# A change to a kernel

A Trainium2 kernel in raw Bass. Each change is traced through the code before it is run; then its result is given, and at the end why.

## The inputs

The reference program's inputs, by name, type and shape:

~~~text
L0_attn_x: float32 [4, 1024, 128]
L0_attn_Wq: float32 [128, 512]
L0_attn_Wkv: float32 [128, 1024]
L0_attn_Wout: float32 [512, 128]
L0_attn_lambda_q1: float32 [32]
L0_attn_lambda_k1: float32 [32]
L0_attn_lambda_q2: float32 [32]
L0_attn_lambda_k2: float32 [32]
L0_attn_gamma: float32 [64]
L0_ffn_sim_matrix: float32 [128, 16]
L0_ffn_gates: float32 [16]
L0_ffn_q_proj: float32 [16, 128, 64]
L0_ffn_k_proj: float32 [16, 128, 64]
L0_ffn_v_proj: float32 [16, 128, 64]
L0_ffn_o_proj: float32 [16, 64, 128]
~~~

## The kernel

This version passes the check below. Parts that the changes do not touch are left out, as marked.

~~~python
import math
from contextlib import ExitStack
import numpy as np
import concourse.bass as bass
from concourse import mybir
F32 = mybir.dt.float32
F16 = mybir.dt.float16
BF16 = mybir.dt.bfloat16
U32 = mybir.dt.uint32
ALU = mybir.AluOpType
ACT = mybir.ActivationFunctionType
AX = mybir.AxisListType
P = 128
B, T, C = 4, 1024, 128
NT = T // P
H, D = 8, 32
DV = 2 * D
G = H // 2
STEPS = B * G
UNITS = 16
ITERS = STEPS // 2
SLOTS = 2 * UNITS
HALF = T // 2
# ... lines 24 to 26 left out
LN_EPS = 1e-5
# ... lines 28 to 46 left out
E, DE = 16, 64
MASKED = -1e30
GATE_LEAST = 1e-12
WSCALE = 64.0
# ... lines 51 to 61 stand in the diff
SPLIT_PRODUCTS = ((0, 0), (0, 1), (1, 0))
def unit_of(s):
# ... lines 64 to 68 left out
    half, rest = divmod(s - lag, 8)
# ... lines 70 to 88 left out
def block_kernel(nc, x, wq, wkv, wout, lq1, lk1, lq2, lk2, gamma, sim, gates, eq, ek, ev, eo, out):
    ctx = ExitStack()
    with ctx:
# ... lines 92 to 96 left out
        def sem(name):
            return ctx.enter_context(nc.semaphore(name))
        resid = sb("resid", [P, B * NT, C])
# ... lines 100 to 109 left out
        sgate = sb("sgate", [P, E])
        small = sb("small", [P, 8, E])
        iota = sb("iota", [P, E])
        ones = sb("ones", [P, P])
        identb = sb("identb", [P, P], BF16)
        identh = sb("identh", [P, P], F16)
# ... lines 116 to 122 stand in the diff
        gs = sb("gs", [P, 8, B * NT])
        part1 = ExitStack()
        stack_of["memory"] = part1
        xg = sb("xg", [P, 2, T])
        wg = sb("wg", [P, 2, 3, P])
        split = sb("split", [P, 4, T], F16)
# ... lines 129 to 150 left out
        trans_ps = ps("trans_ps", [P, 2, 512])
# ... lines 152 to 161 left out
        rw_all = sb("rw_all", [P, B * NT, E])
        top8 = sb("top8", [P, B * NT, 8])
        top8i = sb("top8i", [P, B * NT, 8], U32)
        top2f = sb("top2f", [P, B * NT, 2])
# ... lines 166 to 174 left out
        gl = sb("gl", [P, 8, B * NT, E])
# ... lines 176 to 181 left out
        t_ps = ps("t_ps", [P, 2, 512])
        s2_ps = ps("s2_ps", [P, T])
        qkv_ps = ps("qkv_ps", [P, 512])
        qk_ps = ps("qk_ps", [P, 1024], F16)
        o2_ps = ps("o2_ps", [P, 512])
        y_ps = ps("y_ps", [P, 512])
# ... lines 188 to 195 left out
        high_ok = {"q": sem("q_high_ok"), "k": sem("k_high_ok")}
        low_ok = {"q": sem("q_low_ok"), "k": sem("k_low_ok")}
        v_ok, scaled_P, scaled_A = sem("v_ok"), sem("scaled_P"), sem("scaled_A")
        score_ok, max_ok, exp_ok, rec_ok, c_ok, mix_ok = (sem(n) for n in ("score_ok", "max_ok", "exp_ok", "rec_ok", "c_ok", "mix_ok"))
        trans_ok, pv_ok, attnT_ok = (sem(n) for n in ("trans_ok", "pv_ok", "attnT_ok"))
        probT_ok = (sem("probT_ok_0"), sem("probT_ok_1"))
        rows_ok, attn_copied, stat_ok, root_A, root_P, root_seen, root_V, norm_P = (
            sem(n) for n in ("rows_ok", "attn_copied", "stat_ok", "root_A", "root_P", "root_seen", "root_V", "norm_P"))
        cols_ok, attn_nT_ok, out_ok, resid_ok = (sem(n) for n in ("cols_ok", "attn_nT_ok", "out_ok", "resid_ok"))
        rms_least_ok = sem("rms_least_ok")
        experts_in = sem("experts_in")
# ... lines 207 to 215 stand in the diff
            "xs", "xs_hi", "xs_lo", "qkv", "hi", "lo", "kv_read", "kv_first", "qkt_ps", "qkt", "s", "max", "exp",
            "pT_ps", "pT_A", "pT_V", "pv", "rec", "mx", "mT_ps", "mT_hi", "mT_lo", "y", "y_done"))
# ... lines 218 to 228 stand in the diff
        def misc_free(eng, s, it, first, last):
            kind, which = misc_fill_before(s, first, last)
            if kind in PARTS:
                read(eng, kind, 2 * it + which)
            elif kind == "ln":
# ... lines 234 to 254 left out
        def _(sp):
# ... lines 256 to 282 left out
            def stack(kind, par, j, scored=None):
                halves, tiles = 2 * (j + 1), None if scored is None else 2 * scored
# ... lines 285 to 341 left out
        def _(pool):
# ... lines 343 to 360 left out
            def tokens(ap):
                return ap.unsqueeze(2).to_broadcast([P, NT, C])
            def tiles(ap):
                return ap.rearrange("p (t c) -> p t c", t=NT)
# ... lines 365 to 381 left out
            def root(h):
# ... lines 383 to 389 left out
                pool.tensor_scalar(u, u, -0.5 * RMS_SHIFT ** 1.5, 1.5 * RMS_SHIFT ** 0.5, ALU.mult, ALU.add).then_inc(root_P, 1)
# ... lines 391 to 393 left out
                pool.tensor_tensor(u, t, eps, ALU.add).then_inc(root_P, 1)
            def norm(h):
                pool.wait_ge(root_V, h + 1)
# ... lines 397 to 417 stand in the diff
                        norm(h - 2)
            for h in range(2):
# ... lines 420 to 422 left out
            def weights_low(n):
                e0, e1 = W_PARTS[n]
                pool.wait_ge(w_hi, n + 1)
# ... lines 426 to 462 stand in the diff
            pe.wait_ge(c2_v, 1)
            pe.wait_ge(iota_ok, 1)
            pe.matmul(misc_ps[:, 0:E], ones[:, :], small[:, 0, :], start=True, stop=True).then_inc(c2_p, 1)
            pe.wait_ge(ln_v, 10)
            for t in range(NT):
                mm = pe.transpose(trans_ps[:, t // 4, t % 4 * P:(t % 4 + 1) * P], xn[0][:, t * P:(t + 1) * P], ident[:, :])
# ... lines 469 to 590 left out
            def project(h):
                pe.wait_ge(attn_nT_ok, h + 1)
                for t in range(4):
# ... lines 594 to 602 stand in the diff
                        mm.then_inc(g_T, 1)
            def gate_logits(b):
# ... lines 605 to 610 stand in the diff
                                       simn_split[:, w_part, :], start=k == 0, stop=k == 2)
                mm.then_inc(g_lg, 1)
            for bank in range(2):
                pe.wait_ge(probT_ok[bank], 8 * HALVES)
            pe.wait_ge(attnT_ok, HALVES - 1)
# ... lines 616 to 618 left out
            pe.wait_ge(resid_ok, HALVES - 2)
# ... lines 620 to 625 left out
            pe.wait_ge(attn_copied, 2 * (HALVES - 1))
            columns(HALVES - 2)
            last_values(6)
            last_values(7)
# ... lines 630 to 650 stand in the diff
            def tiles2(it, first, last):
                for t in range(NT + PART2_LAG if last else NT):
# ... lines 653 to 655 left out
                    def bank_read(bank, before):
# ... lines 657 to 662 left out
                    def experts(group):
# ... lines 664 to 671 left out
                        if m == 0 and group != 1:
                            pe.wait_ge(w_lo, max(group, 1))
                        for e in range(4 * group, 4 * group + 4):
                            for n, (x_part, w_part) in enumerate(SPLIT_PRODUCTS):
                                mm = pe.matmul(qkv_ps[:, 0:3 * DE], xsT[:, t % X_BUFS, x_part, e, :], ew_split[:, w_part, e, :],
                                               start=e == 0 and n == 0, stop=e == E - 1 and n == 2)
                        if group == 3:
                            mm.then_inc(qkv_ok, 1)
                    def p_transposes(bank):
                        v = (t - 2) % NT
                        if not live(2):
# ... lines 683 to 690 stand in the diff
                        for kb in range(4 * bank, min(v, 4 * bank + 3) + 1):
                            mm = pe.transpose(t_ps[:, bank, kb % 4 * P:(kb % 4 + 1) * P],
                                              p2[:, v % 2, kb * P:(kb + 1) * P], ident[:, :])
                        mm.then_inc(pT_ps, 2 if v < 4 else 1)
# ... lines 695 to 702 stand in the diff
                        bank_read(bank, ("p", "y of m - 1"))
                        for g in range(4):
                            e = 8 * bank + 2 * g
                            mm = pe.transpose(t_ps[:, bank, g * P:(g + 1) * P],
# ... lines 707 to 770 left out
        def _(act):
# ... lines 772 to 774 left out
            def rsqrt_seed(y, l, v, ready, n, done_sem, k):
                act.wait_ge(ready, n)
                act.activation(l, v, ACT.Ln).then_inc(done_sem, 1)
                act.wait_ge(done_sem, k + 1)
                act.activation(y, l, ACT.Exp, scale=-0.5).then_inc(done_sem, 1)
# ... lines 780 to 807 left out
            for b in range(1, B):
                act.wait_ge(ln_centred, b)
                act.activation(xsq[b], xc[b], ACT.Square).then_inc(ln_sq, 1)
            act.wait_ge(ln_v, 14)
# ... lines 812 to 823 stand in the diff
            def weights_high(n):
                e0, e1 = W_PARTS[n]
                act.wait_ge(w_scaled, min(n, 1) + 1)
                act.activation(ew_split[:, 0, e0:e1, :], ew[:, e0:e1, :], ACT.Copy).then_inc(w_hi, 1)
            def slots(it, first, last):
                end = LAST_SLOTS if last else SLOTS
                for s in range(end):
                    n = SLOTS * it + s
                    def softmax(sub):
# ... lines 833 to 837 left out
                        act.activation(prob2[:, n % 4, :] if sub else prob1[:, n % PROBS, :], score_ps[:, sub, :], ACT.Exp,
                                       bias=negmax[:, s % 2, sub:sub + 1],
                                       accum_out=sums[:, s // 8, sub, s % 8:s % 8 + 1]).then_inc(exp_ok, 1)
# ... lines 841 to 862 left out
                    if half is not None:
# ... lines 864 to 870 left out
                        act.activation(tl[:, 2, :], tl[:, 1, :], ACT.Exp, scale=-0.5).then_inc(root_A, 1)
                    if s < SLOTS:
                        softmax(1)
                    if n >= 1 and s <= SLOTS and ((n - 1) % 8 in ACT_SCALES or n - 1 == LAST_UNIT):
                        act.wait_ge(c_ok, n)
                        r = (n - 1) % PROBS
                        act.activation(prob2[:, (n - 1) % 4, :], prob2[:, (n - 1) % 4, :], ACT.Copy, scale=ccol[:, r:r + 1]).then_inc(scaled_A, 1)
                    half = half_at(s, COPY_LAG, first, last)
                    if half is not None:
                        act.wait_ge(pv_ok, 8 * (4 * it + half + 1))
# ... lines 881 to 896 stand in the diff
            slots(ITERS - 1, False, True)
            def gate_high(b):
                if b >= 2:
                    act.wait_ge(g_lg, b - 1)
                for half in range(2):
                    act.wait_ge(g_T, 2 * b + half + 1)
                    act.activation(x2T[:, b % 2, 0, half * HALF:(half + 1) * HALF], gate_ps(b, half), ACT.Copy).then_inc(g_A, 1)
            def gate_exp(b):
                cols = slice(b * NT, (b + 1) * NT)
                act.wait_ge(g_ein, b + 1)
                act.activation(gl[:, 6, cols, :], gl[:, 7, cols, :], ACT.Exp).then_inc(g_exp, 1)
            def rows_copies(h, src):
                act.wait_ge(rows_ok, h + 1)
                act.wait_ge(norm_P, h)
                act.activation(attn[:, :, :, :].rearrange("p t h d -> p (t h d)"), src, ACT.Copy).then_inc(attn_copied, 1)
                act.activation(attn_sq[:, :, :, :].rearrange("p t h d -> p (t h d)"), src, ACT.Square,
                               scale=DV ** -0.5).then_inc(attn_copied, 1)
            def root_seed(h):
                act.wait_ge(root_P, 5 * h)
                act.activation(tl[:, 5, :], sums[:, h % 4, 0, :], ACT.Copy, scale=RMS_EPS).then_inc(root_A, 1)
                act.wait_ge(stat_ok, h + 1)
                act.activation(tl[:, 1, :], tl[:, 0, :], ACT.Ln, bias=rms_least[:, :], scale=RMS_SHIFT).then_inc(root_A, 1)
                act.wait_ge(root_A, 3 * h + 2)
                act.activation(tl[:, 2, :], tl[:, 1, :], ACT.Exp, scale=-0.5).then_inc(root_A, 1)
# ... lines 921 to 923 left out
                act.activation(attn_nT[:, :, :].rearrange("p t q -> p (t q)"), misc_ps[:, :], ACT.Copy).then_inc(attn_nT_ok, 1)
# ... lines 925 to 967 stand in the diff
                    def live(lag):
                        return not (first and t < lag) and not (last and t - lag >= NT)
# ... lines 970 to 977 stand in the diff
                        if not (first and t == 1):
# ... lines 979 to 989 left out
                    if live(1):
# ... lines 991 to 996 left out
                        act.activation(p2[:, v % 2, 0:keys], s2_ps[:, 0:keys], ACT.Exp, bias=nm2[:, v % 2:v % 2 + 1],
                                       accum_out=sum2[:, v % 2:v % 2 + 1]).then_inc(exp2, 1)
# ... lines 999 to 1005 left out
                    if live(0):
# ... lines 1007 to 1015 left out
                        act.activation(qs[:, t % 2, 1, :].rearrange("p (n d) -> p n d", n=2),
                                       qkv_ps[:, DE:2 * DE].unsqueeze(1).to_broadcast([P, 2, DE]), ACT.Copy,
                                       scale=1.0 / WSCALE).then_inc(hi2, 1)
# ... lines 1019 to 1028 left out
        def _(dve):
# ... lines 1030 to 1036 left out
            def tiles(ap):
                return ap.rearrange("p (t c) -> p t c", t=NT)
            def tokens(ap):
                return ap.unsqueeze(2).to_broadcast([P, NT, C])
            links = {}
            def link(ins, sm):
                links[sm.name] = links.get(sm.name, 0) + 1
                ins.then_inc(sm, 1)
                dve.wait_ge(sm, links[sm.name])
            def polished(y, v, t, u, sm, done=None):
                link(dve.tensor_tensor(t, v, y, ALU.mult), sm)
                link(dve.tensor_tensor(t, t, y, ALU.mult), sm)
                link(dve.tensor_scalar(t, t, -0.5, 1.5, ALU.mult, ALU.add), sm)
                link(dve.tensor_tensor(u, t, y, ALU.mult), done or sm)
# ... lines 1051 to 1088 left out
            def proj_low(part, j, src):
                kind, half = part[0], int(part[1])
                dve.wait_ge(high_ok[kind], 2 * j + half + 1)
                cols = slice(half * HALF, (half + 1) * HALF)
# ... lines 1093 to 1108 left out
            dve.tensor_scalar(lam[:, 5:6], lam[:, 4:5], LAMBDA_INIT, None, ALU.subtract).then_inc(lam_ok, 1)
            dve.wait_ge(lam_ok, 1)
            for b in range(1, B):
                dve.wait_ge(ln_sq, b + 1)
                dve.tensor_reduce(stat[:, 0, b * NT:(b + 1) * NT], tiles(xsq[b]), AX.X, ALU.add).then_inc(ln_v, 1)
            dve.wait_ge(ln_v, 13)
            dve.tensor_scalar(stat[:, 2, NT:], stat[:, 0, NT:], 1.0 / C, LN_EPS, ALU.mult, ALU.add).then_inc(ln_v, 1)
            dve.wait_ge(ln_y, 4)
            newton(stat[:, 4, NT:], stat[:, 2, NT:], stat[:, 5, NT:], stat[:, 6, NT:], ln_v, 14)
            dve.tensor_tensor(stat[:, 7, NT:], stat[:, 4, NT:], stat[:, 6, NT:], ALU.mult).then_inc(ln_scale, 1)
            def rows(x, b):
# ... lines 1120 to 1147 stand in the diff
                r = LAST_UNIT % PROBS
                dve.tensor_tensor(prob1[:, r, :], prob1[:, r, :], prob2[:, LAST_UNIT % 4, :], ALU.add).then_inc(mix_ok, 1)
            def last_stat(h):
                dve.wait_ge(attn_copied, 2 * (h + 1))
                dve.wait_ge(root_P, 5 * h)
                dve.tensor_reduce(tl[:, 0, :].rearrange("p (h t) -> p h t", h=2),
                                  attn_sq[:, :, :, :].rearrange("p t h d -> p h t d"), AX.X, ALU.add).then_inc(stat_ok, 1)
# ... lines 1155 to 1163 left out
            def slots(it, first, last):
                end = LAST_SLOTS if last else SLOTS
                for s in range(end):
# ... lines 1167 to 1192 left out
                    if half is not None:
# ... lines 1194 to 1196 left out
                        rows = resid[:, bass.ds(tile0, 4), :]
                        dve.tensor_tensor(rows, rows, misc_ps[:, :].rearrange("p (t c) -> p t c", t=4),
                                          ALU.add).then_inc(resid_ok, 1)
                    if s + 1 < SLOTS or not last:
                        row_max(n + 1, s + 1, 0)
                    if last and s == SLOTS + 2:
                        last_mix()
                    copy_probT(dve, dve.tensor_copy, s, n, it, 1, first, last)
                    half = half_at(s, STAT_LAG, first, last)
                    if half is not None:
# ... lines 1207 to 1218 stand in the diff
            slots(ITERS - 1, False, True)
            def gate_low(b):
                for half in range(2):
                    dve.wait_ge(g_A, 2 * b + half + 1)
                    cols = slice(half * HALF, (half + 1) * HALF)
                    dve.tensor_tensor(x2T[:, b % 2, 1, cols], gate_ps(b, half), x2T[:, b % 2, 0, cols],
                                      ALU.subtract).then_inc(g_V, 1)
            def per_token(ap):
                return ap.unsqueeze(2).to_broadcast([P, NT, E])
# ... lines 1228 to 1242 stand in the diff
                lg = rows(gl[:, 0, :, :], b)
                best = rows(top8, b)[:, :, 0:1].rearrange("p t a -> p (t a)")
                two, idx = rows(top2f, b), rows(top8i, b)
                link(dve.tensor_scalar(per_tile(1, b), best, 0.0, None, ALU.max), g_v)
# ... lines 1247 to 1259 stand in the diff
            def gate_weights(b):
                dve.wait_ge(g_exp, b + 1)
                link(dve.tensor_tensor(rows(gl[:, 1, :, :], b), rows(gl[:, 6, :, :], b), rows(gl[:, 5, :, :], b), ALU.mult), g_v)
                link(dve.tensor_reduce(per_tile(0, b), rows(gl[:, 1, :, :], b), AX.X, ALU.add), g_v)
                link(dve.reciprocal(per_tile(1, b), per_tile(0, b)), g_v)
                link(dve.tensor_tensor(rows(rw_all, b), rows(gl[:, 1, :, :], b), per_token(per_tile(1, b)), ALU.mult), rw_ok)
            def x_low(m, r):
# ... lines 1267 to 1322 stand in the diff
                    def live(lag):
                        return not (first and t < lag) and not (last and t - lag >= NT)
# ... lines 1325 to 1360 left out
                    if live(3):
                        for bank in range(2):
                            dve.wait_ge(mT_hi, 2 * (m - 3) + bank + 1)
                            dve.tensor_tensor(mxT[:, 1, 4 * bank:4 * bank + 4, :],
                                              t_ps[:, bank, :].rearrange("p (g q) -> p g q", g=4),
                                              mxT[:, 0, 4 * bank:4 * bank + 4, :], ALU.subtract).then_inc(mT_lo, 1)
                    if live(0):
                        dve.wait_ge(hi2, 2 * (m + 1))
                        dve.wait_ge(kv_read, m + 1)
                        dve.scalar_tensor_tensor(out=qs[:, t % 2, 0, DE:2 * DE], in0=qkv_ps[:, 0:DE], scalar=DE ** -0.5 / WSCALE,
                                                 in1=qs[:, t % 2, 0, 0:DE], op0=ALU.mult, op1=ALU.subtract).then_inc(lo2, 1)
                        dve.scalar_tensor_tensor(out=qs[:, t % 2, 2, :].rearrange("p (n d) -> p n d", n=2),
# ... lines 1373 to 1379 stand in the diff
            tiles2(B - 1, False, True)
_INS = ["L0_attn_x", "L0_attn_Wq", "L0_attn_Wkv", "L0_attn_Wout", "L0_attn_lambda_q1", "L0_attn_lambda_k1",
# ... lines 1382 to 1396 left out
~~~

## The check

Each version is built for the chip and then run in the instruction-level simulator with its race detector on. The run must end, and the outputs must be finite and agree with the reference within bounds. A version can fail by a data race, a semaphore race, a deadlock, NaN or inf, wrong values, a read of memory that it has not written, or a refusal by the build. The simulator fills memory that was never written with NaN and refuses most reads of bytes that still belong to an earlier tile. The race detector takes semaphore waits and drains, with what follows from them, as order. Queue order serves between TensorE's matmuls and transposes, except in the row-tile case below; on another engine it does not order a compute instruction's write after an earlier compute instruction's read, whatever the distance. It also counts as data races, when nothing orders them, two engines on one PSUM bank and 32-partition quadrant, reads included; two matmuls from different row tiles of one tiling mode into one bank and quadrant; and two Pool instructions in which different Q7 cores both read or both write the same 16 partitions, the cores being counted from each operand's start partition. A wait on an engine's compute instruction covers its earlier compute instructions. Most reads of SBUF or PSUM bytes last written under another tensor's name are refused, padding included.

## Change 1, to the kernel above

~~~diff
--- before.py
+++ after.py
@@ -51,11 +51,14 @@
 PART2_LAG = 4
 X_AHEAD = 2
 X_BUFS = 4
-SUM_SLOTS = {3: 0, 11: 1, 19: 2}
+SUM_SLOTS = {(ITERS - 2, 8): 0, (ITERS - 2, 16): 1, (ITERS - 2, 24): 2}
+SQUARE_SLOTS = {(ITERS - 2, 12): (0, 3), (ITERS - 2, 20): (3, 6), (ITERS - 2, 24): (6, 7), (ITERS - 2, 28): (7, 10),
+                (ITERS - 1, 4): (10, 13), (ITERS - 1, 12): (13, 16), (ITERS - 1, 16): (16, 17), (ITERS - 1, 20): (17, 20),
+                (ITERS - 1, 24): (20, 21), (ITERS - 1, 28): (21, 24)}
 LAST_SLOTS = SLOTS + TRANS_LAG
 LAST_UNIT = STEPS * UNITS - 1
 HALVES = 2 * STEPS
-TOPS = 2 * NT + 3
+GROUPS = (slice(0, 3 * NT), slice(3 * NT, 4 * NT))
 RSQ_SHIFT = 2.0 ** 30
 RSQ_LEAST = 2.0 ** -64
 RMS_SHIFT = 2.0 ** 16
@@ -116,7 +119,6 @@
         causal = sb("causal", [P, P], BF16)
         prob1 = sb("prob1", [P, PROBS, T])
         prob2 = sb("prob2", [P, 4, T])
-        x2sq = [prob1[:, k, :] for k in (1, 2, 4, 4)]
         attnT_last = prob2[:, 2, 0:HALF]
         xs_split = prob1[:, 0:4, :].bitcast(F16).rearrange("p (r n) (e c) -> p r n e c", r=2, c=C)
         x2n = xnT.rearrange("p (t c) -> p t c", c=C)
@@ -207,9 +209,9 @@
         const2_in, iota_ok, mask_ok = sem("const2_in"), sem("iota_ok"), sem("mask_ok")
         g_top, w_scaled, w_hi, w_lo = sem("g_top"), sem("w_scaled"), sem("w_hi"), sem("w_lo")
         c2_v, c2_a, c2_p = sem("c2_v"), sem("c2_a"), sem("c2_p")
-        g_sum, g_mean, g_c, g_sq, g_ss, g_var, g_y, g_scale, g_nrm, g_n, g_T, g_A, g_V, g_lg, g_v, g_seen, g_ein, g_exp, rw_ok = (
-            sem("g_" + n) for n in ("sum", "mean", "centred", "sq", "ss", "var", "y", "scale", "norm_in", "normed",
-                                    "T", "A", "V", "lg", "v", "seen", "exp_in", "exp", "rw"))
+        g_sum, g_mean, g_sq, g_var, g_y, g_scale, g_nrm, g_n, g_T, g_A, g_V, g_lg, g_v, g_pool, g_seen, g_sub, g_root, g_ein, g_exp, g_kept, g_rec, rw_ok = (
+            sem("g_" + n) for n in ("sum", "mean", "sq", "var", "y", "scale", "norm_in", "normed",
+                                    "T", "A", "V", "lg", "v", "pool", "seen", "logit", "root", "exp_in", "exp", "kept", "rec", "rw"))
         xT_in = [sem(f"p2_xT_in{n}") for n in range(X_BUFS)]
         (xs_ok, xs_hi, xs_lo, qkv_ok, hi2, lo2, kv_read, kv_first_ok, qkt_ps, qkt_ok, s2_ok, max2, exp2, pT_ps,
          pT_A, pT_V, pv2, rec2_ok, mx_ok, mT_ps, mT_hi, mT_lo, y_ok, y_done) = (sem("p2_" + n) for n in (
@@ -218,11 +220,15 @@
         stored = [sem("stored0"), sem("stored1")]
         C2V = 12
         def gate_ps(b, half):
-            if b < 3:
+            if b in (0, 2):
                 return t_ps[:, half, :]
+            if b == 1:
+                return s2_ps[:, half * 512:(half + 1) * 512]
             return (y_ps[:, :], s2_ps[:, 512:1024])[half]
         def logits_ps(b):
-            return (qkv_ps, y_ps, t_ps[:, 1, :], s2_ps[:, 512:1024])[b][:, 0:NT * E]
+            return (qkv_ps[:, :] if b < 3 else s2_ps[:, 512:1024])[:, 0:NT * E]
+        def tops(b):
+            return b * 2 * NT + 3 * (b > 0)
         W_PARTS = ((0, 8), (8, 12), (12, 16))
         def act_scaled(units):
             return sum(n % 8 in ACT_SCALES or n == LAST_UNIT for n in range(units))
@@ -397,21 +403,10 @@
                 pool.tensor_tensor(attn_n[:, :, :, :], attn[:, :, :, :],
                                    tl[:, 6, :].rearrange("p (h t) -> p t h", h=2).unsqueeze(3).to_broadcast([P, 4, 2, DV]),
                                    ALU.mult).then_inc(norm_P, 1)
-            def rows(x, b):
-                return x[:, b * NT:(b + 1) * NT, :]
-            def centre(b):
-                pool.wait_ge(g_mean, b + 1)
-                pool.tensor_tensor(rows(x2n, b), rows(resid, b), tokens(gs[:, 1, b * NT:(b + 1) * NT]), ALU.add).then_inc(g_c, 1)
-            def scale(b):
-                pool.wait_ge(g_scale, b + 1)
-                pool.wait_ge(g_c, b + 1)
-                pool.tensor_tensor(rows(x2n, b), rows(x2n, b), tokens(gs[:, 0, b * NT:(b + 1) * NT]), ALU.mult).then_inc(g_n, 1)
             def units(h, tail):
                 for u in range(8):
                     if 8 * h + u < LAST_UNIT:
                         mix(8 * h + u, (8 * h + u) % PROBS)
-                    if h == HALVES - 1 and u in (0, 2):
-                        centre(u // 2)
                     if tail and u == ROOT_AFTER:
                         root(h - 2)
                     if tail and u == NORM_AFTER:
@@ -426,37 +421,125 @@
                 pool.tensor_tensor(ew_split[:, 1, e0:e1, :], ew[:, e0:e1, :], ew_split[:, 0, e0:e1, :], ALU.subtract).then_inc(w_lo, 1)
             def scale_by_experts(m):
                 if m % NT == 0:
-                    pool.wait_ge(g_n, m // NT + 1)
+                    pool.wait_ge(g_n, m + NT)
                     pool.wait_ge(rw_ok, m // NT + 1)
-                if m:
-                    pool.wait_ge(xs_lo, m)
+                if m >= 2:
+                    pool.wait_ge(xs_lo, m - 1)
                 pool.tensor_tensor(xs[:, m % 2, :, :], x2n[:, bass.ds(m, 1), :].to_broadcast([P, E, C]),
                                    rw_all[:, bass.ds(m, 1), :].rearrange("p a e -> p e a").to_broadcast([P, E, C]),
                                    ALU.mult).then_inc(xs_ok, 1)
-            scale(0)
-            pool.wait_ge(g_nrm, 1)
+            pool_links = {}
+            def link(ins, sm=g_pool):
+                pool_links[sm.name] = pool_links.get(sm.name, 0) + 1
+                ins.then_inc(sm, 1)
+                pool.wait_ge(sm, pool_links[sm.name])
+            def rows(x, b):
+                return x[:, b * NT:(b + 1) * NT]
+            def per_token(ap):
+                return ap.unsqueeze(2).to_broadcast([P, NT, E])
+            late = GROUPS[1]
+            def polished(k_out, done):
+                y, v, t = gs[:, 4, late], gs[:, 2, late], gs[:, 5, late]
+                link(pool.tensor_tensor(t, v, y, ALU.mult))
+                link(pool.tensor_tensor(t, t, y, ALU.mult))
+                link(pool.tensor_scalar(t, t, -0.5, 1.5, ALU.mult, ALU.add))
+                pool.tensor_tensor(gs[:, k_out, late], t, y, ALU.mult).then_inc(done, 1)
+            def ln2_mean():
+                pool.wait_ge(g_sum, B)
+                pool.tensor_scalar(gs[:, 1, late], gs[:, 0, late], -1.0 / C, 1.0, ALU.mult, ALU.mult).then_inc(g_mean, 1)
+            def ln2_variance():
+                pool.wait_ge(g_sq, B * NT)
+                pool.tensor_scalar(gs[:, 2, late], gs[:, 7, late], 1.0 / C, LN_EPS, ALU.mult, ALU.add).then_inc(g_var, 1)
+            def ln2_root():
+                pool.wait_ge(g_var, 2)
+                pool.wait_ge(g_y, 6)
+                polished(0, g_scale)
+                pool.wait_ge(g_scale, 2)
+                link(pool.tensor_tensor(gs[:, 5, late], gs[:, 0, late], gs[:, 0, late], ALU.mult))
+                link(pool.tensor_tensor(gs[:, 5, late], gs[:, 5, late], gs[:, 7, late], ALU.mult))
+                pool.tensor_scalar(gs[:, 2, late], gs[:, 5, late], RSQ_SHIFT, RSQ_LEAST, ALU.mult, ALU.max).then_inc(g_nrm, 1)
+            def norm_root():
+                pool.wait_ge(g_nrm, 2)
+                pool.wait_ge(g_y, 8)
+                polished(3, g_pool)
+                pool_links[g_pool.name] += 1
+                pool.wait_ge(g_pool, pool_links[g_pool.name])
+                pool.tensor_scalar(gs[:, 3, late], gs[:, 3, late], RSQ_SHIFT ** 0.5, 1.0 / GATE_LEAST, ALU.mult, ALU.min).then_inc(g_root, 1)
+            def gate_logit(b):
+                pool.wait_ge(g_seen, b + 1)
+                pool.tensor_tensor(rows(gl[:, 0, :, :], b), rows(gl[:, 1, :, :], b),
+                                   sgate[:, :].unsqueeze(1).to_broadcast([P, NT, E]), ALU.subtract).then_inc(g_sub, 1)
+            def gate_chosen(b):
+                lg = rows(gl[:, 0, :, :], b)
+                best = rows(top8, b)[:, :, 0:1].rearrange("p t a -> p (t a)")
+                two, idx = rows(top2f, b), rows(top8i, b)
+                one, zero = rows(gs[:, 1, :], b), rows(gs[:, 0, :], b)
+                pool.wait_ge(g_top, tops(b) + 2 * NT)
+                link(pool.tensor_scalar(one, best, 0.0, 1.0, ALU.max, ALU.mult))
+                link(pool.tensor_scalar(rows(gl[:, 2, :, :], b), lg, 0.0, 1.0, ALU.max, ALU.mult))
+                pool.tensor_tensor(rows(gl[:, 7, :, :], b), rows(gl[:, 2, :, :], b), per_token(one), ALU.subtract).then_inc(g_ein, 1)
+                link(pool.tensor_scalar(zero, best, 0.0, float(E), ALU.is_gt, ALU.mult))
+                link(pool.tensor_copy(two, idx[:, :, 0:2]))
+                link(pool.tensor_tensor(two, two, zero.unsqueeze(2).to_broadcast([P, NT, 2]), ALU.add))
+                for n in range(2):
+                    if n == 0:
+                        pool.wait_ge(g_ein, b + 1)
+                    same = rows(gl[:, 2 + n, :, :], b)
+                    link(pool.tensor_tensor(same, iota[:, :].unsqueeze(1).to_broadcast([P, NT, E]),
+                                            two[:, :, n:n + 1].to_broadcast([P, NT, E]), ALU.subtract))
+                    link(pool.tensor_scalar(same, same, 0.0, 1.0, ALU.is_equal, ALU.mult))
+                link(pool.tensor_tensor(rows(gl[:, 4, :, :], b), rows(gl[:, 2, :, :], b), rows(gl[:, 3, :, :], b), ALU.add))
+                link(pool.tensor_scalar(rows(gl[:, 2, :, :], b), lg, 0.0, 1.0, ALU.is_gt, ALU.mult))
+                link(pool.tensor_tensor(rows(gl[:, 5, :, :], b), rows(gl[:, 2, :, :], b), rows(gl[:, 4, :, :], b), ALU.add))
+            def gate_kept(b):
+                pool.wait_ge(g_exp, b + 1)
+                pool.tensor_tensor(rows(gl[:, 1, :, :], b), rows(gl[:, 6, :, :], b), rows(gl[:, 5, :, :], b), ALU.mult).then_inc(g_kept, 1)
+            def gate_weights(b):
+                pool.wait_ge(g_rec, b)
+                pool.tensor_tensor(rows(rw_all, b), rows(gl[:, 1, :, :], b), per_token(rows(gs[:, 1, :], b)), ALU.mult).then_inc(rw_ok, 1)
+            pool.wait_ge(g_scale, 1)
             weights_low(0)
+            pool.wait_ge(g_sub, 1)
+            weights_low(1)
             root(HALVES - 2)
             norm(HALVES - 2)
-            weights_low(1)
             scale_by_experts(0)
             weights_low(2)
+            scale_by_experts(1)
+            gate_logit(1)
+            gate_logit(2)
             root(HALVES - 1)
-            scale_by_experts(1)
+            scale_by_experts(2)
             pool.wait_ge(cols_ok, HALVES - 1)
             norm(HALVES - 1)
-            scale(1)
-            centre(2)
-            scale_by_experts(2)
+            gate_chosen(1)
+            scale_by_experts(3)
             pool.wait_ge(w_hi, 4)
             pool.tensor_tensor(eow_split[:, 1, :, :], eow[:, :, :], eow_split[:, 0, :, :], ALU.subtract).then_inc(w_lo, 1)
-            centre(3)
-            scale_by_experts(3)
-            scale(2)
+            gate_kept(1)
             scale_by_experts(4)
-            scale(3)
-            for m in range(5, B * NT):
+            ln2_mean()
+            scale_by_experts(5)
+            ln2_variance()
+            ln2_root()
+            gate_weights(1)
+            scale_by_experts(6)
+            norm_root()
+            gate_chosen(2)
+            scale_by_experts(7)
+            gate_kept(2)
+            for m in range(8, B * NT):
                 scale_by_experts(m)
+                if m == 8:
+                    gate_weights(2)
+                elif m == 9:
+                    gate_logit(3)
+                elif m == 11:
+                    gate_chosen(3)
+                elif m == 13:
+                    gate_kept(3)
+                elif m == 15:
+                    gate_weights(3)
         @block.tensor
         def _(pe):
             pe.wait_ge(ident_ok, 2)
@@ -594,9 +677,11 @@
                     mm = pe.matmul(misc_ps[:, t * P:(t + 1) * P], attn_nT[:, t, :], wo_sb[:, G - 1, :], start=True, stop=True)
                 mm.then_inc(out_ok, 1)
             def gate_transposes(b):
-                pe.wait_ge(g_n, b + 1)
-                if b:
-                    pe.wait_ge(g_V, 2 * b)
+                pe.wait_ge(g_n, NT * (b + 1))
+                if b == 2:
+                    pe.wait_ge(g_V, 2)
+                elif b == 3:
+                    pe.wait_ge(g_V, 6)
                 for t in range(NT):
                     mm = pe.transpose(gate_ps(b, t // 4)[:, t % 4 * P:(t % 4 + 1) * P], x2n[:, b * NT + t, :], ident[:, :])
                     if t % 4 == 3:
@@ -605,6 +690,8 @@
                 pe.wait_ge(g_V, 2 * (b + 1))
                 if b == 0:
                     pe.wait_ge(c2_v, C2V)
+                elif b < 3:
+                    pe.wait_ge(g_seen, b)
                 for t in range(NT):
                     for k, (x_part, w_part) in enumerate(SPLIT_PRODUCTS):
                         mm = pe.matmul(logits_ps(b)[:, t * E:(t + 1) * E], x2T[:, b % 2, x_part, t * P:(t + 1) * P],
@@ -630,21 +717,20 @@
             project(HALVES - 2)
             pe.wait_ge(attnT_ok, HALVES)
             transposed_rows(attnT_last, trans_ps[:, 1, :])
+            gate_transposes(1)
+            gate_transposes(2)
+            gate_logits(1)
+            gate_logits(2)
             pe.wait_ge(mask_ok, 6)
+            pe.wait_ge(g_seen, 3)
             def between(m, group):
                 if m == 0 and group == 1:
                     pe.wait_ge(resid_ok, HALVES - 1)
                     columns(HALVES - 1)
                 elif m == 0 and group == 3:
                     project(HALVES - 1)
-                    gate_transposes(1)
-                elif m == 1 and group == 3:
+                elif m == 2 and group == 3:
                     pe.wait_ge(resid_ok, HALVES)
-                    gate_logits(1)
-                    gate_transposes(2)
-                elif m == 2 and group == 3:
-                    gate_logits(2)
-                    pe.wait_ge(g_seen, 2)
                     gate_transposes(3)
                 elif m == 3 and group == 3:
                     gate_logits(3)
@@ -683,8 +769,6 @@
                             return
                         if bank == 0:
                             pe.wait_ge(exp2, m - 1)
-                        if bank == 0 and m == 2:
-                            pe.wait_ge(g_V, 5)
                         if 4 * bank > v:
                             return
                         bank_read(bank, ("y of m - 1",))
@@ -695,8 +779,6 @@
                     def m_transposes(bank):
                         if not live(3):
                             return
-                        if m == 3 and bank == 1:
-                            pe.wait_ge(g_seen, 3)
                         v = (t - 3) % NT
                         if bank == 0:
                             pe.wait_ge(mx_ok, m - 2)
@@ -812,12 +894,14 @@
             act.activation(stat[:, 3, NT:], stat[:, 2, NT:], ACT.Ln).then_inc(ln_y, 1)
             act.wait_ge(ln_y, 3)
             act.activation(stat[:, 4, NT:], stat[:, 3, NT:], ACT.Exp, scale=-0.5).then_inc(ln_y, 1)
-            def ln2_squares(b):
-                act.wait_ge(g_c, b + 1)
-                act.activation(x2sq[b], x2n[:, b * NT:(b + 1) * NT, :].rearrange("p t c -> p (t c)"), ACT.Square).then_inc(g_sq, 1)
-            def seed(b, ready, k):
-                cols = slice(b * NT, (b + 1) * NT)
-                rsqrt_seed(gs[:, 4, cols], gs[:, 3, cols], gs[:, 2, cols], ready, b + 1, g_y, 4 * b + k)
+            def ln2_squares(m0, m1):
+                act.wait_ge(g_mean, (m1 - 1) // NT + 1)
+                for m in range(m0, m1):
+                    act.activation(x2n[:, m, :], resid[:, m, :], ACT.Square, bias=gs[:, 1, m:m + 1],
+                                   accum_out=gs[:, 7, m:m + 1]).then_inc(g_sq, 1)
+            def seed(group, ready, k):
+                cols = GROUPS[group]
+                rsqrt_seed(gs[:, 4, cols], gs[:, 3, cols], gs[:, 2, cols], ready, group + 1, g_y, 4 * group + k)
             def weights_scaled(part):
                 e0, e1 = ((0, 8), (8, 16))[part]
                 act.activation(ew[:, e0:e1, :], ew[:, e0:e1, :], ACT.Copy, scale=WSCALE).then_inc(w_scaled, 1)
@@ -881,16 +965,15 @@
                         if not (first and half == 0):
                             act.wait_ge(out_ok, 4 * it + half)
                         act.activation(attnT[:, :], attn_ps[:, :], ACT.Copy).then_inc(attnT_ok, 1)
-                    if last and s == SLOTS:
-                        act.wait_ge(trans_ok, 2 * (LAST_UNIT - 3))
-                        ln2_squares(0)
+                    if (it, s) in SQUARE_SLOTS:
+                        ln2_squares(*SQUARE_SLOTS[it, s])
+                    elif last and s == SLOTS:
+                        seed(0, g_var, 0)
                     elif last and s == SLOTS + 1:
                         act.wait_ge(experts_in, 16 * 5)
                         weights_scaled(0)
-                        seed(0, g_var, 0)
                     elif last and s == SLOTS + 2:
-                        act.wait_ge(trans_ok, 2 * (LAST_UNIT - 2))
-                        ln2_squares(1)
+                        weights_high(0)
             slots(0, True, False)
             for it in range(1, ITERS - 1):
                 slots(it, False, False)
@@ -925,43 +1008,41 @@
             def x_high(m, r):
                 act.wait_ge(xs_ok, m + 1)
                 act.activation(xs_split[:, r, 0, :, :], xs[:, r, :, :], ACT.Copy).then_inc(xs_hi, 1)
-            weights_high(0)
+            weights_scaled(1)
             gate_high(0)
+            seed(0, g_nrm, 2)
+            weights_high(1)
             rows_copies(HALVES - 2, misc_ps[:, :])
-            seed(0, g_nrm, 2)
             root_seed(HALVES - 2)
-            weights_scaled(1)
-            weights_high(1)
             weights_high(2)
-            seed(1, g_var, 0)
             columns_copy(HALVES - 2)
             gate_exp(0)
             act.activation(eow[:, :, :], eow[:, :, :], ACT.Copy, scale=WSCALE).then_inc(w_scaled, 1)
             act.wait_ge(pv_ok, 8 * HALVES)
             act.wait_ge(mix_ok, STEPS * UNITS)
             act.activation(attnT_last, attn_ps[:, :], ACT.Copy).then_inc(attnT_ok, 1)
+            gate_high(1)
+            rows_copies(HALVES - 1, trans_ps[:, 1, :])
+            x_high(0, 0)
+            gate_high(2)
+            root_seed(HALVES - 1)
             act.wait_ge(w_scaled, 3)
             act.activation(eow_split[:, 0, :, :], eow[:, :, :], ACT.Copy).then_inc(w_hi, 1)
-            rows_copies(HALVES - 1, trans_ps[:, 1, :])
-            x_high(0, 0)
-            root_seed(HALVES - 1)
-            seed(1, g_nrm, 2)
             x_high(1, 1)
             columns_copy(HALVES - 1)
-            ln2_squares(2)
             def extra(m):
                 if m == 0:
-                    gate_high(1)
-                    seed(2, g_var, 0)
+                    gate_exp(1)
                 elif m == 1:
-                    seed(2, g_nrm, 2)
-                    gate_high(2)
-                    ln2_squares(3)
+                    ln2_squares(3 * NT, 4 * NT)
+                    seed(1, g_var, 0)
                 elif m == 2:
-                    seed(3, g_nrm, 2)
+                    seed(1, g_nrm, 2)
                     gate_high(3)
-                elif m in (3, 6, 9):
-                    gate_exp(m // 3)
+                elif m == 5:
+                    gate_exp(2)
+                elif m == 11:
+                    gate_exp(3)
             def tiles2(it, first, last):
                 for t in range(NT + PART2_LAG if last else NT):
                     m = NT * it + t
@@ -970,8 +1051,6 @@
                     if not (last and t + X_AHEAD >= NT):
                         act.wait_ge(xT_in[t % X_BUFS], 32 * (NT // X_BUFS * it + t // X_BUFS + 1))
                         x_high(m + X_AHEAD, t % 2)
-                    if m == 2:
-                        seed(3, g_var, 0)
                     if live(1):
                         v = (t - 1) % NT
                         act.wait_ge(qkt_ps, m)
@@ -1120,28 +1199,38 @@
                 return x[:, b * NT:(b + 1) * NT, :]
             def per_tile(k, b):
                 return gs[:, k, b * NT:(b + 1) * NT]
-            def ln2_mean(b):
+            def ln2_sum(b):
                 dve.wait_ge(resid_ok, 2 * G * (b + 1))
                 dve.tensor_reduce(per_tile(0, b), rows(resid, b), AX.X, ALU.add).then_inc(g_sum, 1)
+            def ln2_mean(b):
+                ln2_sum(b)
                 dve.wait_ge(g_sum, b + 1)
                 dve.tensor_scalar(per_tile(1, b), per_tile(0, b), -1.0 / C, None, ALU.mult).then_inc(g_mean, 1)
-            def ln2_variance(b):
-                dve.wait_ge(g_sq, b + 1)
-                dve.tensor_reduce(per_tile(7, b), tiles(x2sq[b]), AX.X, ALU.add).then_inc(g_ss, 1)
-                dve.wait_ge(g_ss, b + 1)
-                dve.tensor_scalar(per_tile(2, b), per_tile(7, b), 1.0 / C, LN_EPS, ALU.mult, ALU.add).then_inc(g_var, 1)
-            def ln2_root(b):
-                dve.wait_ge(g_var, b + 1)
-                dve.wait_ge(g_y, 4 * b + 2)
-                polished(per_tile(4, b), per_tile(2, b), per_tile(5, b), per_tile(0, b), g_v, g_scale)
-            def norm_squares(b):
-                link(dve.tensor_tensor(per_tile(5, b), per_tile(0, b), per_tile(0, b), ALU.mult), g_v)
-                link(dve.tensor_tensor(per_tile(5, b), per_tile(5, b), per_tile(7, b), ALU.mult), g_v)
-                link(dve.tensor_scalar(per_tile(2, b), per_tile(5, b), RSQ_SHIFT, RSQ_LEAST, ALU.mult, ALU.max), g_nrm)
-            def norm_root(b):
-                dve.wait_ge(g_y, 4 * b + 4)
-                polished(per_tile(4, b), per_tile(2, b), per_tile(5, b), per_tile(3, b), g_v)
-                link(dve.tensor_scalar(per_tile(3, b), per_tile(3, b), RSQ_SHIFT ** 0.5, 1.0 / GATE_LEAST, ALU.mult, ALU.min), g_v)
+            def ln2_variance():
+                dve.wait_ge(g_sq, 3 * NT)
+                cols = GROUPS[0]
+                dve.tensor_scalar(gs[:, 2, cols], gs[:, 7, cols], 1.0 / C, LN_EPS, ALU.mult, ALU.add).then_inc(g_var, 1)
+            def ln2_root():
+                cols = GROUPS[0]
+                dve.wait_ge(g_var, 1)
+                dve.wait_ge(g_y, 2)
+                polished(gs[:, 4, cols], gs[:, 2, cols], gs[:, 5, cols], gs[:, 0, cols], g_v, g_scale)
+            def ln2_normed(b):
+                if b == 3:
+                    dve.wait_ge(g_scale, 2)
+                for m in range(b * NT, (b + 1) * NT):
+                    dve.tensor_scalar(x2n[:, m, :], resid[:, m, :], gs[:, 1, m:m + 1], gs[:, 0, m:m + 1],
+                                      ALU.add, ALU.mult).then_inc(g_n, 1)
+            def norm_squares():
+                cols = GROUPS[0]
+                link(dve.tensor_tensor(gs[:, 5, cols], gs[:, 0, cols], gs[:, 0, cols], ALU.mult), g_v)
+                link(dve.tensor_tensor(gs[:, 5, cols], gs[:, 5, cols], gs[:, 7, cols], ALU.mult), g_v)
+                link(dve.tensor_scalar(gs[:, 2, cols], gs[:, 5, cols], RSQ_SHIFT, RSQ_LEAST, ALU.mult, ALU.max), g_nrm)
+            def norm_root():
+                cols = GROUPS[0]
+                dve.wait_ge(g_y, 4)
+                polished(gs[:, 4, cols], gs[:, 2, cols], gs[:, 5, cols], gs[:, 3, cols], g_v)
+                link(dve.tensor_scalar(gs[:, 3, cols], gs[:, 3, cols], RSQ_SHIFT ** 0.5, 1.0 / GATE_LEAST, ALU.mult, ALU.min), g_root)
             def last_mix():
                 dve.wait_ge(scaled_A, act_scaled(LAST_UNIT + 1))
                 dve.wait_ge(mix_ok, LAST_UNIT)
@@ -1207,12 +1296,12 @@
                         dve.wait_ge(attn_copied, 2 * (4 * it + half + 1))
                         dve.tensor_reduce(tl[:, 0, :].rearrange("p (h t) -> p h t", h=2),
                                           attn_sq[:, :, :, :].rearrange("p t h d -> p h t d"), AX.X, ALU.add).then_inc(stat_ok, 1)
-                    if last and s in SUM_SLOTS:
-                        ln2_mean(SUM_SLOTS[s])
+                    if (it, s) in SUM_SLOTS:
+                        ln2_mean(SUM_SLOTS[it, s])
                     elif last and s == SLOTS:
-                        ln2_variance(0)
+                        ln2_variance()
                     elif last and s == SLOTS + 2:
-                        ln2_root(0)
+                        ln2_root()
             slots(0, True, False)
             for it in range(1, ITERS - 1):
                 slots(it, False, False)
@@ -1228,15 +1317,19 @@
             def per_expert(ap):
                 return ap.unsqueeze(1).to_broadcast([P, NT, E])
             def gate_read(b):
+                if b == 3:
+                    dve.wait_ge(g_root, 2)
                 dve.wait_ge(g_lg, b + 1)
                 link(dve.tensor_tensor(rows(gl[:, 1, :, :], b), logits_ps(b).rearrange("p (t e) -> p t e", t=NT),
                                        per_token(per_tile(3, b)), ALU.mult), g_seen)
             def gate_top(b):
-                lg = rows(gl[:, 0, :, :], b)
-                link(dve.tensor_tensor(lg, rows(gl[:, 1, :, :], b), per_expert(sgate[:, :]), ALU.subtract), g_v)
+                if b == 0:
+                    dve.tensor_tensor(rows(gl[:, 0, :, :], b), rows(gl[:, 1, :, :], b), per_expert(sgate[:, :]),
+                                      ALU.subtract).then_inc(g_sub, 1)
+                dve.wait_ge(g_sub, b + 1)
                 for t in range(b * NT, (b + 1) * NT):
                     dve.max(out=top8[:, t, :], in_=gl[:, 0, t, :]).then_inc(g_top, 1)
-                dve.wait_ge(g_top, TOPS * b + NT)
+                dve.wait_ge(g_top, tops(b) + NT)
                 for t in range(b * NT, (b + 1) * NT):
                     dve.max_index(out=top8i[:, t, :], in_max=top8[:, t, :], in_values=gl[:, 0, t, :]).then_inc(g_top, 1)
             def gate_chosen(b):
@@ -1247,13 +1340,13 @@
                 link(dve.scalar_tensor_tensor(out=rows(gl[:, 7, :, :], b), in0=lg, scalar=0.0, in1=per_token(per_tile(1, b)),
                                               op0=ALU.max, op1=ALU.subtract), g_ein)
                 dve.tensor_scalar(per_tile(0, b), best, 0.0, float(E), ALU.is_gt, ALU.mult).then_inc(g_top, 1)
-                dve.wait_ge(g_top, TOPS * b + 2 * NT + 1)
+                dve.wait_ge(g_top, 2 * NT + 1)
                 link(dve.tensor_copy(two, idx[:, :, 0:2]), g_v)
                 link(dve.tensor_tensor(two, two, per_tile(0, b).unsqueeze(2).to_broadcast([P, NT, 2]), ALU.add), g_v)
                 for n in range(2):
                     dve.tensor_tensor(rows(gl[:, 2 + n, :, :], b), per_expert(iota[:, :]),
                                       two[:, :, n:n + 1].to_broadcast([P, NT, E]), ALU.is_equal).then_inc(g_top, 1)
-                dve.wait_ge(g_top, TOPS * (b + 1))
+                dve.wait_ge(g_top, 2 * NT + 3)
                 link(dve.tensor_tensor(rows(gl[:, 4, :, :], b), rows(gl[:, 2, :, :], b), rows(gl[:, 3, :, :], b), ALU.add), g_v)
                 link(dve.scalar_tensor_tensor(out=rows(gl[:, 5, :, :], b), in0=lg, scalar=0.0, in1=rows(gl[:, 4, :, :], b),
                                               op0=ALU.is_gt, op1=ALU.add), g_v)
@@ -1267,56 +1360,51 @@
                 dve.wait_ge(xs_hi, m + 1)
                 dve.tensor_tensor(xs_split[:, r, 1, :, :], xs[:, r, :, :], xs_split[:, r, 0, :, :],
                                   ALU.subtract).then_inc(xs_lo, 1)
-            ln2_variance(1)
-            norm_squares(0)
+            def gate_sums(b):
+                dve.wait_ge(g_kept, b)
+                link(dve.tensor_reduce(per_tile(0, b), rows(gl[:, 1, :, :], b), AX.X, ALU.add), g_v)
+                dve.reciprocal(per_tile(1, b), per_tile(0, b)).then_inc(g_rec, 1)
+            dve.wait_ge(g_scale, 1)
+            ln2_normed(0)
+            norm_squares()
             gate_low(0)
-            norm_root(0)
+            norm_root()
+            gate_read(0)
             last_stat(HALVES - 2)
-            gate_read(0)
             gate_top(0)
             last_root(HALVES - 2)
             gate_chosen(0)
             gate_weights(0)
             last_add(HALVES - 2)
+            ln2_normed(1)
+            ln2_normed(2)
+            gate_low(1)
+            gate_read(1)
             last_stat(HALVES - 1)
             x_low(0, 0)
-            ln2_root(1)
-            norm_squares(1)
+            gate_low(2)
+            gate_read(2)
             last_root(HALVES - 1)
+            gate_top(1)
             x_low(1, 1)
-            norm_root(1)
+            gate_top(2)
             def extra(m):
                 if m == 0:
                     last_add(HALVES - 1)
-                    ln2_mean(3)
-                    ln2_variance(2)
-                elif m == 1:
-                    ln2_root(2)
-                    norm_squares(2)
+                    ln2_sum(3)
                 elif m == 2:
-                    gate_read(1)
-                    norm_root(2)
-                    ln2_root(3)
-                    norm_squares(3)
-                elif m in (3, 6, 9):
-                    gate_chosen(m // 3)
-                elif m in (4, 7, 10):
-                    gate_weights(m // 3)
-                if m == 3:
-                    norm_root(3)
+                    gate_sums(1)
+                    ln2_normed(3)
+                elif m == 3:
                     gate_low(3)
                 elif m == 4:
                     gate_read(3)
-            def extra_end(m):
-                if m == 0:
-                    gate_low(1)
-                elif m == 1:
-                    ln2_variance(3)
-                    gate_low(2)
-                elif m in (2, 5, 8):
-                    if m == 2:
-                        gate_read(2)
-                    gate_top((m + 1) // 3)
+                elif m == 6:
+                    gate_sums(2)
+                elif m == 8:
+                    gate_top(3)
+                elif m == 12:
+                    gate_sums(3)
             def tiles2(it, first, last):
                 for t in range(NT + PART2_LAG if last else NT):
                     m = NT * it + t
@@ -1373,7 +1461,6 @@
                                                  in0=qkv_ps[:, DE:2 * DE].unsqueeze(1).to_broadcast([P, 2, DE]), scalar=1.0 / WSCALE,
                                                  in1=qs[:, t % 2, 1, :].rearrange("p (n d) -> p n d", n=2),
                                                  op0=ALU.mult, op1=ALU.subtract).then_inc(lo2, 1)
-                        extra_end(m)
             tiles2(0, True, False)
             for it in range(1, B - 1):
                 tiles2(it, False, False)
~~~

### Trace

1. Hunks in order.
- Constants: `SUM_SLOTS` is keyed by (it, s), `SQUARE_SLOTS` is new, and `GROUPS` splits gs columns 0..23 and 24..31.
- `x2sq` (over prob1) goes.
- Semaphores: out go g_c and g_ss; in come g_pool, g_sub, g_root, g_kept, g_rec.
- PSUM: `gate_ps(1)` moves to s2_ps, and logits 0..2 share qkv_ps. `tops(b)` is new.
- Pool: centre/scale leave; the late LN2 group and the gate work of batches 1..3 arrive. The xs wait is loosened.
- PE: gate work of batches 1 and 2 moves before tile 0, and two waits in the tile loop go.
- ACT: squares per token tile into x2n with `accum_out` in gs[7]; expert weights and gate copies are reordered.
- DVE: `ln2_normed`, grouped roots, `gate_sums`.

2. Do the early sums hang DVE? ITERS is 8, HALVES 32, four halves per iteration. `ln2_mean(2)` at (6, 24) waits `resid_ok` 24. `last_add(HALVES - 2)` handles half 30, so half 29 is added by slot 35 of iteration 7. Half 23 is 48 slots earlier, at latest slot 19 of iteration 6. Batches 0 and 1 need only 8 and 16. The sums do not hang DVE.

3. Squares: ranges (0,3),(3,6),(6,7),(7,10) in iteration 6, then (10,13),(13,16),(16,17),(17,20),(20,21),(21,24) in iteration 7. That is 24 tiles, each once. (7,10) waits `g_mean` 2, made at slot 16. (16,17) waits 3, made at (6, 24). ACT overwrites x2n, which is xnT, for batches 0..2 while steps 12..15 use batch 3. The projection reads are in lines left out. Batch 3's part is overwritten only in `extra(1)`, after `g_mean` 4, `g_sum` 4 and `resid_ok` 32.

4. Group 0 root: DVE at slot 32 waits `g_sq` 24, makes `g_var` 1; ACT seeds at the end of slot 32, `g_y` 1 and 2; DVE at slot 34 waits 2. The direction of waiting between ACT and DVE is reversed at slot 32, but the printed DVE work before it names only ACT work of earlier position. `norm_squares` makes `g_nrm` 1, the seed makes `g_y` 4. The late group uses k = 4 and 6, giving 6 and 8, which Pool waits for.

5. Can a wait be met by the wrong engine's increment, now that g_mean, g_var, g_scale, g_nrm, g_root, g_sub, g_ein and rw_ok each have two writers? Pool's `g_mean` 4 follows `g_sum` 4, later on DVE than its wait on `g_sq` 24, hence later than ACT's low `g_mean` waits. Pool's `g_var`, `g_scale`, `g_nrm` and `g_root` follow that. Pool's `g_sub` 2 follows `g_seen` 2, after DVE's `gate_top(0)` wait. ACT's wait on `g_ein` 1 precedes `gate_high(1)`, on which `g_seen` 2 and then Pool's increment depend. `gate_kept(1)` waits `g_exp` 2 before `gate_chosen(2)` increments again.

6. `tops`: batch 0 makes 16 + 3 = 19. Batch 1 waits 27, ends 35; `tops(2)` = 35, ends 51; `tops(3)` = 51, ends 67. Pool waits 35, 51, 67. The counts agree.

7. PSUM. Gate 1 writes s2_ps after `attnT_ok` HALVES, which ACT gives after `mix_ok` 256, so the old scores are consumed. Gate 2 writes t_ps after `g_V` 2. Logits 1 and 2 wait `g_seen` 1 and 2, and tile 0's qkv_ps matmuls follow `g_seen` 3. That also follows `g_V` 6, so both reads of t_ps and s2_ps are over, which replaces the removed waits `g_V` 5 and `g_seen` 3. Gate 3 keeps `resid_ok` HALVES for y_ps. The PSUM overlay itself is partly unseen.

8. Startup cycle? PE transposes(1) wait `g_n` 16, given by DVE after `last_add(30)`, whose project(30) is earlier on PE. Logits(1) need `g_V` 4, from DVE `gate_low(1)` behind ACT `gate_high(1)`, after `gate_exp(0)` and `attnT_ok`; no PE work further on is needed. ACT `rows_copies(31)` needs `norm_P` 31, from Pool `norm(30)`, placed before Pool's first wait on `g_seen` 2. DVE `x_low(0, 0)` needs xs_ok 1, also before it. `gate_top(1)` needs `g_sub` 2; Pool then runs root(31), norm(31). The chain advances.

9. Tile loop. Pool `gate_kept(1)` needs ACT tile 0. `ln2_mean` needs DVE tile 0, whose `last_add(31)` needs PE project(31), columns_copy(31) being before the ACT loop. ACT at tile 1 waits `g_var` 2, past Pool's scale(5), which needs `xs_lo` 4, that is x_high(3). The printed `x_high(m + X_AHEAD, ...)` stands early in the tile; the call of `extra` is left out. DVE tile 2 needs `g_scale` 2, given after `g_y` 6 from ACT tile 1. PE's transposes(3) then get `g_n` 32, and ACT's `gate_high(3)` gets `g_T` 8.

10. Later: scale(8) needs `rw_ok` 2, issued before scale(6). `gate_kept(2)` needs ACT tile 5, which needs only xs_ok 8. gate_weights(2) needs DVE tile 6, whose x_low(8) follows scale(8), already issued. gate_chosen(3) after scale(11) needs DVE tile 8, requiring xs_ok 11. gate_kept(3) after scale(13) needs ACT tile 11, requiring xs_ok 14. gate_weights(3) comes after scale(15), needing DVE tile 12 and xs_ok 15; `rw_ok` 4 precedes scale(24).

11. Looser `xs_lo, m - 1`: xs slot m % 2 was last read by x_low(m - 2), count m - 1, which itself waited for x_high(m - 2). Exact. scale(1) now runs with no xs_lo wait, so the bytes under xs[:, 1] matter; their placement is unseen. Pool is already past `rw_ok` 1, hence past PE's gate_logits(0).

12. Pool hazards in `gate_chosen`: gl[2] is read by the unlinked gl[7] write, and the `g_ein` wait at n == 0 stands before its overwrite. gs[1] and gs[0] of batch b are overwritten after `g_top`, hence after `ln2_normed(b)`; a wait covers earlier instructions. In `ln2_root` the gs[5] rewrite follows `g_scale` 2. In `norm_root`, `g_nrm` 2 covers the gs[5] read, and the manual count matches `polished(3, g_pool)`.

13. Same-engine DVE: `gate_chosen(0)` overwrites gs[1] of batch 0 after many links following `ln2_normed(0)`. `ln2_normed(3)` overwrites ACT's squares after `g_scale` 2, past `g_sq` 32.

14. Legality and values: Pool touches only SBUF, as the Trainium skill's PSUM page demands; logits leave PSUM through DVE `gate_read`. (lg > 0) + one-hots, exp times that, sum and reciprocal match the old formulas. Equality through subtract and `is_equal` 0 is exact for small integers. Whether the builder takes comparisons in Pool `tensor_scalar` the Trainium skill does not say.

15. No fault is found. The riskiest new access is gate_transposes(1) into s2_ps, closed by `pe.wait_ge(attnT_ok, HALVES)`, with `pe.wait_ge(g_seen, 3)` closing its reuse. The residue is unseen overlays under xs[:, 1] and ew_split, and the `extra` call position. The forecast is that it passes; a data race would be the next likeliest.

Verdict before the run: it passes the check (chance of passing: 77 in 100).

### Result

The version passed the check. It also gave the right result on a Trainium2 chip.

## Why change 1 passed

A near version deadlocked:

~~~text
DeadlockException: Deadlock detected!
simulate(): machine quiescent with 21 timeline(s) still parked — deadlock:
  core 0 I-15426: parked on SemWait { wait: SyncWait { sync_type: semaphore, id: 179, ant_name: Some("g_var"), wait_mode: sem_ge_imm, wait_value: Some(2), wait_reg: None }, receive_overhead_ns: 8 }
  core 0 I-19350: parked on SemWait { wait: SyncWait { sync_type: semaphore, id: 203, ant_name: Some("p2_xs_hi"), wait_mode: sem_ge_imm, wait_value: Some(5), wait_reg: None }, receive_overhead_ns: 7 }
[cut]
~~~

From that version to this one:

~~~diff
--- before.py
+++ after.py
@@ -520,8 +520,8 @@
             scale_by_experts(4)
             ln2_mean()
-            gate_weights(1)
             scale_by_experts(5)
             ln2_variance()
             ln2_root()
+            gate_weights(1)
             scale_by_experts(6)
             norm_root()
~~~

Pool's new in-order list was the easiest place to break. `gate_weights(1)` waits for `g_rec` 1, which DVE makes in `gate_sums(1)`, called from `extra(2)`. ACT's `extra(1)` runs `seed(1, g_var, 0)`, which waits for `g_var` 2, made by Pool's `ln2_variance()`.

The near version put `gate_weights(1)` ahead of `ln2_variance()`. Its message shows one instruction parked on `g_var` 2, which fits ACT's seed, and one on `p2_xs_hi` 5, likely DVE's `x_low` for m = 4. That increment belongs to ACT's `x_high` for m = 4 in tile 2, behind the parked seed. The cycle is Pool on `g_rec` 1, DVE on `p2_xs_hi` 5, ACT on `g_var` 2. Pool's own wait is in the part cut from the message, so that link comes from the code.

Here `ln2_variance()` and `ln2_root()` come first. Their waits, `g_sq` 32 and `g_y` 6, are met by ACT's `extra(1)`. `scale_by_experts(5)` before them needs only `xs_lo` 4 from DVE. ACT then reaches tile 2, where `xs_ok` 5 already stands, so DVE gets its fifth `xs_hi` and makes `g_rec` 1. `rw_ok` 2 is not needed until `scale_by_experts(8)`. The rule is from the code: each engine's stream passes its waits in order, so no wait may depend on work behind it.

The trace in hindsight. Step 9 carried the outcome. It followed ACT's tile 1 to `g_var` 2 past scale(5), but left out the `g_rec` 1 wait of `gate_weights(1)`, the one the near version broke. Step 10 counted that call only as "issued before scale(6)", without asking what it waits for.

One statement in step 10 is false. Step 10: "ACT tile 5, which needs only xs_ok 8"; that tile also waits on `xT_in` and on `qkt_ps` 5.

Steps 2 (the slot of half 29), 3 (projection reads), 7 and 11 (overlays) and 9 (where `extra` is called) rested on left-out lines. The result settles for this version that these places brought no fault and that the build takes the comparisons in Pool's `tensor_scalar`. The chip run gave the right result.

To carry over. When gate work moves into another engine's in-order list, take each moved wait, find the tile in which its producer runs, and check that nothing this producer needs, through the third engine as well, stands later in the same list.
